# A change to a kernel

A Trainium2 kernel in raw Bass. Each change is traced through the code before it is run; then its result is given, and at the end why.

## The inputs

From the reference program:

~~~python
kernel_name = 'mk_macaron_d1_jaxref_r8_d97eaf'
_drawn_inputs = setup_inputs
def setup_inputs(seed: int=0):
    np.random.seed(seed)
    _w = jnp.asarray
    def _L0_attn_setup():
        import jax, jax.numpy as jnp
        import numpy as np
        HIDDEN = 128
        TILE = 128
        key = jax.random.key(seed)
        ks = jax.random.split(key, 9)
        B, S, D = (2, 512, HIDDEN)
        s = 1.0 / np.sqrt(D)
        return {'batch': jax.random.normal(ks[0], (B, S, D), jnp.float32), 'Wq': jax.random.normal(ks[1], (D, D), jnp.float32) * s, 'bq': jax.random.normal(ks[2], (D,), jnp.float32) * 0.01, 'Wk': jax.random.normal(ks[3], (D, D), jnp.float32) * s, 'bk': jax.random.normal(ks[4], (D,), jnp.float32) * 0.01, 'Wv': jax.random.normal(ks[5], (D, D), jnp.float32) * s, 'bv': jax.random.normal(ks[6], (D,), jnp.float32) * 0.01, 'Wo': jax.random.normal(ks[7], (D, D), jnp.float32) * s, 'bo': jax.random.normal(ks[8], (D,), jnp.float32) * 0.01}
    _L0_attn_in = _L0_attn_setup()
    def _L0_ffn_setup():
        import jax, jax.numpy as jnp
        import numpy as np
        TOP_K = 2
        E = 8
        D = 128
        F = 256
        B, S = (2, 128)
        key = jax.random.key(seed)
        ks = jax.random.split(key, 8)
        sc = 0.02
        return {'x_bsD': jax.random.normal(ks[0], (B, S, D), dtype=jnp.float32), 'router_DE': jax.random.normal(ks[1], (D, E), dtype=jnp.float32) * sc, 'w_in_shared_FD': jax.random.normal(ks[2], (F, D), dtype=jnp.float32) * sc, 'w_out_shared_DF': jax.random.normal(ks[3], (D, F), dtype=jnp.float32) * sc, 'w_swiglu_FD': jax.random.normal(ks[4], (F, D), dtype=jnp.float32) * sc, 'w_in_eDF': jax.random.normal(ks[5], (E, D, F), dtype=jnp.float32) * sc, 'w_swiglu_eDF': jax.random.normal(ks[6], (E, D, F), dtype=jnp.float32) * sc, 'w_out_eFD': jax.random.normal(ks[7], (E, F, D), dtype=jnp.float32) * sc}
    _L0_ffn_in = _L0_ffn_setup()
    _d = {'L0_attn_batch': _L0_attn_in['batch'], 'L0_attn_Wq': _L0_attn_in['Wq'], 'L0_attn_bq': _L0_attn_in['bq'], 'L0_attn_Wk': _L0_attn_in['Wk'], 'L0_attn_bk': _L0_attn_in['bk'], 'L0_attn_Wv': _L0_attn_in['Wv'], 'L0_attn_bv': _L0_attn_in['bv'], 'L0_attn_Wo': _L0_attn_in['Wo'], 'L0_attn_bo': _L0_attn_in['bo'], 'L0_ffn_router_DE': _L0_ffn_in['router_DE'], 'L0_ffn_w_in_shared_FD': _L0_ffn_in['w_in_shared_FD'], 'L0_ffn_w_out_shared_DF': _L0_ffn_in['w_out_shared_DF'], 'L0_ffn_w_swiglu_FD': _L0_ffn_in['w_swiglu_FD'], 'L0_ffn_w_in_eDF': _L0_ffn_in['w_in_eDF'], 'L0_ffn_w_swiglu_eDF': _L0_ffn_in['w_swiglu_eDF'], 'L0_ffn_w_out_eFD': _L0_ffn_in['w_out_eFD']}
    _x0 = _d['L0_attn_batch']
    _d['L0_attn_batch'] = jax.random.normal(jax.random.fold_in(jax.random.key(seed), 1), (16, 512, 128), dtype=_x0.dtype)
    del _x0
    return _d
def setup_inputs(seed=0):
    import zlib
    import numpy as np
    out = dict(_drawn_inputs(seed))
    spreads = {}
    factors = {'L0_attn_bq': 8.0,
     'L0_attn_bk': 8.0,
     'L0_attn_bv': 5.242,
     'L0_attn_bo': 5.433,
     'L0_ffn_router_DE': 8.0,
     'L0_ffn_w_in_shared_FD': 6.836,
     'L0_ffn_w_out_shared_DF': 6.76,
     'L0_ffn_w_swiglu_FD': 6.826,
     'L0_ffn_w_in_eDF': 8.0,
     'L0_ffn_w_swiglu_eDF': 8.0,
     'L0_ffn_w_out_eFD': 8.0}
    for name, (base, spread) in spreads.items():
        noise = np.random.default_rng([zlib.crc32(name.encode()), seed]).standard_normal(out[name].shape)
        drawn = base * np.exp(spread * noise) if base else spread * noise
        out[name] = jnp.asarray(drawn.astype(out[name].dtype))
    for name, factor in factors.items():
        out[name] = (out[name] * factor).astype(out[name].dtype)
    return out
~~~

## The kernel

This version passes the check below. Parts that the changes do not touch are left out, as marked.

~~~python
from contextlib import ExitStack
import concourse.bass as bass
from concourse import mybir
F32 = mybir.dt.float32
F32R = mybir.dt.float32r
BF16 = mybir.dt.bfloat16
I32 = mybir.dt.int32
U32 = mybir.dt.uint32
ACT = mybir.ActivationFunctionType
ALU = mybir.AluOpType
AXX = mybir.AxisListType.X
P = 128
BT = 4
TOPK = 2
EPS = 1e-5
ds = bass.ds
class Steps:
    def __init__(self, eng, sem, n=0):
        self.eng, self.sem, self.n = eng, sem, n
    def did(self, ins):
        ins.then_inc(self.sem, 1)
        self.n += 1
        return ins
    def mark(self):
        return self.sem, self.n
    def settle(self):
        self.eng.wait_ge(self.sem, self.n)
def macaron(nc, batch, wq, bq, wk, bk, wv, bv, wo, bo, router, w_in_sh, w_out_sh, w_sw_sh,
            w_in_e, w_sw_e, w_out_e, out):
    B, S, D = batch.shape
    E, _, F = w_in_e.shape
    N = B * S
    T = N // P
    NB = T // BT
    W = BT * P
    G = S // P
    FC = F // P
    assert D == P and S == W and FC == 2 and E == 8
    CAP = N + 2 * P
    SLOTS = 8
    XB = 10
    NT = TOPK * T // 2 + E - 1
    NW = -(-NT // SLOTS)
# ... lines 44 to 49 stand in the diff
    ROW = D + 2
    PADS = TOPK * N
    SCALE = float(D) ** -0.5
    SENT = BT * TOPK * 16
    RB = 4
    AB = 3
    YBUFS = 4
    EARLY = 3
    WOVEN = 6
    LATE = EARLY + WOVEN
# ... lines 60 to 63 left out
    out_t = out.rearrange("b (j p) d -> p (b j) d", p=P)
    pairs = nc.dram_tensor("pairs", [E * CAP + DUMMY * 2 * P, ROW], F32).ap()
    results = nc.dram_tensor("results", [PADS + (E + DUMMY) * 2 * P, D], F32).ap()
    results_t = results[0:PADS, :].rearrange("(k t p) d -> p k t d", k=TOPK, p=P)
    with ExitStack() as ctx:
        def sb(name, shape, dt=F32, mem=ctx):
            return mem.enter_context(nc.sbuf_tensor(name, shape, dt))
        def sem(name):
            return ctx.enter_context(nc.semaphore(name))
        def sems(name, n):
            return [sem(f"{name}{i}") for i in range(n)]
        bank = [ctx.enter_context(nc.psum_tensor(f"bank{i}", [P, 512], F32)) for i in range(8)]
        X = sb("X", [P, T, D])
# ... lines 77 to 88 left out
        before = sb("before", [P, P], BF16)
# ... lines 90 to 93 left out
        dest = sb("dest", [P, TOPK, T], I32)
# ... lines 95 to 115 left out
        SC = sb("SC", [P, BT, E])
        TOP = sb("TOP", [P, 2, BT, 8])
        TOPI = sb("TOPI", [P, BT, 8], U32)
        TNH = sb("TNH", [P, 2, BT, TOPK])
        HOT = sb("HOT", [P, BT, TOPK, E])
# ... lines 121 to 123 left out
        PICK = sb("PICK", [P, BT, TOPK, E])
        POS = sb("POS", [P, RB, BT, TOPK], U32)
        vec = sem("vector_steps")
        act_s = sem("scalar_steps")
        pool_s = sem("pool_steps")
        k = dict((n, sem(n)) for n in (
# ... lines 130 to 132 left out
            "rank_taken pay1 pay2 placed up0 up1 silu0 silu1 hid0 hid1 down shared_added xt_high weights_high "
            "half_added xs_scaled xs_turned xs_high xs_low e_weights e_up0 e_up1 e_silu e_hid e_down e_out "
            "summed a_added a_stats a_log a_rstd a_shift a_normed a_turned a_copied q_made k_made v_made "
            "q_ready k_ready v_ready weighed updated r_stats r_log r_rstd kept_split combined").split())
        x_loaded = sems("x_loaded", len(GROUPS))
        y_loaded = sems("y_loaded", 2)
        yf_loaded = sems("yf_loaded", YBUFS)
        scattered1 = sems("scattered1_", RB)
        scattered2 = sems("scattered2_", AB)
        xs_loaded = sems("xs_loaded", XB)
        y_sent = sems("y_sent", XB)
        stored = sems("stored", 2)
# ... lines 145 to 151 left out
        def x_block(b):
            return X[:, BT * b:BT * b + BT, :]
        def x_tile(b, j):
            return X[:, BT * b + j:BT * b + j + 1, :]
        def chunk(ap, j):
            return ap[:, j * P:(j + 1) * P]
        block = ctx.enter_context(nc.Block())
        vec_at = [0]
# ... lines 160 to 179 left out
        def dve_top(dve, st, n):
# ... lines 181 to 183 left out
            for j in range(BT):
                ins = dve.max(TOP[:, n % 2, j, :], SC[:, j, :])
            ins.then_inc(k["topped"], 1)
        def dve_pick(dve, st, n):
            dve.wait_ge(k["topped"], n + 1)
            for j in range(BT):
                ins = dve.max_index(TOPI[:, j, :], TOP[:, n % 2, j, :], SC[:, j, :])
# ... lines 191 to 201 left out
            dve.tensor_tensor(CUMB[:, 2:BT, :], CUMB[:, 2:BT, :], CUMB[:, 0:BT - 2, :], ALU.add).then_inc(k["picked"], 1)
        def dve_place(dve, st, n, buf, ranks):
# ... lines 204 to 212 left out
            with nc.allow_low_precision(reason="row numbers: whole, below 2^24"):
                dve.tensor_reduce(POS[:, buf, :, :], PICK[:, :, :, :], AXX, ALU.add).then_inc(k["placed"], 1)
# ... lines 215 to 222 left out
        def dve_table_ends(dve, st, ffn):
            dve.wait_ge(k["rank_taken"], NB * (ffn + 1))
# ... lines 225 to 233 left out
        def dve_table_levels(dve, st):
            tiles = tcnt[:, 1, :]
            total, level, base, which, spare, over = (one_of[:, n:n + 1] for n in range(6))
# ... lines 237 to 275 left out
            dve.scalar_tensor_tensor(out=found[:, 2:3], in0=level, scalar=float(2 * P), in1=which,
                                     op0=ALU.mult, op1=ALU.add).then_inc(k["tabled"], 1)
        def pe_table(pe, ffn, to):
            pe.wait_ge(k["tabled"], ffn + 1)
            pe.transpose(to[0:1, 2 * P:3 * P], found[:, 2:3], ident[:, :])
            pe.transpose(to[0:1, 3 * P:4 * P], found[:, 0:1], ident[:, :]).then_inc(k["table_turned"], 1)
        def dve_table_rows(dve, st, ffn, to):
            dve.wait_ge(k["table_turned"], ffn + 1)
# ... lines 284 to 292 left out
        def sp_pad(sp, ffn):
            sp.wait_ge(k["pads_known"], ffn + 1)
# ... lines 295 to 300 left out
            sp.wait_ge(k["padded"], 16 * E * (ffn + 1))
        with ExitStack() as mem:
            PAY = sb("PAY1", [P, RB, TOPK, BT, ROW], mem=mem)
# ... lines 304 to 317 left out
            ST = sb("ST1", [P, T, 6], mem=mem)
            MV = sb("MV1", [P, T, 2], mem=mem)
# ... lines 320 to 346 left out
            def _(pool):
                st = Steps(pool, pool_s)
                for m, v in ((ident, 0.0), (before, 1.0), (ones, 1.0), (HOTB, 0.0), (eps_c, EPS)):
                    ins = pool.memset(m[tuple(slice(None) for _ in m.shape)], v)
                    if m is not eps_c:
                        st.did(ins)
                ins.then_inc(k["prep_done"], 1)
# ... lines 354 to 464 left out
            def _(dve):
                st = Steps(dve, vec)
                def moments(b):
                    if b in FIRST_OF:
                        dve.wait_ge(x_loaded[FIRST_OF[b]], 16)
                    for j in range(BT):
                        ins = dve.bn_stats(ST[:, BT * b + j, :], x_tile(b, j).rearrange("p a d -> p (a d)"))
                    st.did(ins)
                    st.settle()
                    for j in range(BT):
                        ins = dve.bn_aggr(MV[:, BT * b + j, :], ST[:, BT * b + j, :])
                    ins.then_inc(k["stats1"], 1)
# ... lines 477 to 481 left out
                def norm(b):
# ... lines 483 to 486 left out
                    for j in range(BT):
                        t = BT * b + j
                        ins = dve.tensor_scalar(PAY[:, b % RB, 0, j:j + 1, 0:D], x_tile(b, j), MV[:, t, 0:1],
                                                RST[:, t:t + 1], ALU.subtract, ALU.mult)
                    ins.then_inc(k["normed"], 1)
                def gate(b):
# ... lines 493 to 495 left out
                    dve.tensor_scalar(PAY[:, b % RB, :, :, AT_GATE:AT_GATE + 1],
                                      TNH[:, b % 2, :, :].rearrange("p j c -> p c j").unsqueeze(3),
                                      0.5, 0.5, ALU.mult, ALU.add).then_inc(k["gated"], 1)
# ... lines 499 to 508 left out
                def add(b):
                    dve.wait_ge(k["down"], b + 1)
                    dve.scalar_tensor_tensor(out=x_block(b), in0=bank[6][:, :].rearrange("p (j d) -> p j d", d=D),
                                             scalar=0.5, in1=x_block(b), op0=ALU.mult, op1=ALU.add)\
                       .then_inc(k["shared_added"], 1)
# ... lines 514 to 593 left out
            def _(pe):
# ... lines 595 to 610 left out
                def down(b):
                    pe.wait_ge(k["hid0"], b + 1)
                    pe.wait_ge(k["hid1"], b + 1)
                    if b:
                        pe.wait_ge(k["shared_added"], b)
                    for j in range(BT):
                        for c in range(FC):
                            mm = pe.matmul(chunk(bank[6], j), HID[:, b % 3, c * W + j * P:c * W + (j + 1) * P], WOS[:, c, :],
# ... lines 619 to 663 left out
        def pe_shared(pe, lo, hi, KH, KL, HID):
            for i in range(lo - 1, hi):
                if i + 1 < hi:
                    b = i + 1
                    for c in range(FC):
                        pe.wait_ge(k["kept_split"], b - WOVEN + 1)
                        pe.wait_ge(k[f"hid{c}"], NB - WOVEN + b)
                        for g in range(2):
                            ps = bank[2 + 2 * c + g]
                            w = slice(g * F + c * P, g * F + (c + 1) * P)
                            pe.matmul(ps[:, :], SHL[:, w], KH[:, b % 2, :], start=True, stop=False)
                            pe.matmul(ps[:, :], SHH[:, w], KL[:, b % 2, :], start=False, stop=False)
                            mm = pe.matmul(ps[:, :], SHH[:, w], KH[:, b % 2, :], start=False, stop=True)
                        mm.then_inc(k[f"up{c}"], 1)
                if i >= lo:
                    pe.wait_ge(k["hid0"], NB - WOVEN + i + 1)
                    pe.wait_ge(k["hid1"], NB - WOVEN + i + 1)
                    pe.wait_ge(k["shared_added"], NB - WOVEN + i)
                    for j in range(BT):
                        for c in range(FC):
                            mm = pe.matmul(chunk(bank[6], j), HID[:, i % 2, c * W + j * P:c * W + (j + 1) * P], WOS[:, c, :],
                                           start=(c == 0), stop=(c == FC - 1))
                    mm.then_inc(k["down"], 1)
        def act_kept_high(act, b, lo, KH):
            act.wait_ge(k["xt_copied"], NB + b + 1)
            if b >= lo + 2:
                act.wait_ge(k["up1"], NB - WOVEN + b - 1)
            act.activation(KH[:, b % 2, :], XTR[:, W * b:W * (b + 1)], ACT.Copy).then_inc(k["xt_high"], 1)
        def act_shared(act, lo, hi, KH, SSG):
            for i in range(lo - 2, hi - 1):
                if lo + 2 <= i + 2 < hi:
                    act_kept_high(act, i + 2, lo, KH)
                if i + 1 >= lo:
                    for c in range(FC):
                        act.wait_ge(k[f"up{c}"], NB - WOVEN + i + 2)
                        act.activation(SSG[:, c, :], bank[2 + 2 * c][:, :], ACT.Silu).then_inc(k[f"silu{c}"], 1)
        def dve_shared_step(dve, i, lo, hi, KH, KL, SSG, HID):
            if lo <= i + 2 < hi:
                b = i + 2
                dve.wait_ge(k["xt_high"], NB - WOVEN + b + 1)
                dve.tensor_tensor(KL[:, b % 2, :], XTR[:, W * b:W * (b + 1)], KH[:, b % 2, :].bitcast(F32),
                                  ALU.subtract).then_inc(k["kept_split"], 1)
            if lo <= i + 1 < hi:
                b = i + 1
                for c in range(FC):
                    dve.wait_ge(k[f"silu{c}"], NB - WOVEN + b + 1)
                    dve.tensor_tensor(HID[:, b % 2, c * W:(c + 1) * W], bank[3 + 2 * c][:, :], SSG[:, c, :], ALU.mult)\
                       .then_inc(k[f"hid{c}"], 1)
            if lo <= i < hi:
                dve.wait_ge(k["down"], NB - WOVEN + i + 1)
                dve.scalar_tensor_tensor(out=x_block(i), in0=bank[6][:, :].rearrange("p (j d) -> p j d", d=D),
                                         scalar=0.5, in1=x_block(i), op0=ALU.mult, op1=ALU.add)\
                   .then_inc(k["shared_added"], 1)
        def experts(ffn):
            done = NT * ffn
            with ExitStack() as own:
                mem = ctx if ffn else own
                XS = sb(f"XS{ffn}", [P, XB, 2, ROW], mem=mem)
                YO = sb(f"YO{ffn}", [P, XB, 2, D], mem=mem)
                XG = sb(f"XG{ffn}", [P, 2, 2, D], mem=mem)
                XSH = sb(f"XSH{ffn}", [P, 2, 2 * P], F32R, mem=mem)
                XSL = sb(f"XSL{ffn}", [P, 2, 2 * P], F32R, mem=mem)
                WX = sb(f"WX{ffn}", [P, 2, 2, 2 * F], F32R, mem=mem)
                SG = sb(f"SG{ffn}", [P, 2, FC * 2 * P], mem=mem)
                HT = sb(f"HT{ffn}", [P, 2, FC * 2 * P], mem=mem)
                halves = 2 * WOVEN if ffn else 0
                ALL = NT + halves
                past = NT * ffn
                gap = NT / (halves + 1)
                tile_at, half_at = [], []
                for i in range(NT):
                    if len(half_at) < halves and i >= gap * (len(half_at) + 1):
                        half_at.append(len(tile_at))
                        tile_at.append(None)
                    tile_at.append(i)
                def is_half(n):
                    return tile_at[n] is None
                def halves_to(n):
                    return half_at.index(n) + 1
                def half_of(n):
                    return EARLY + half_at.index(n) // 2, half_at.index(n) % 2
# ... lines 745 to 750 stand in the diff
                    return (done + i) // XB
                class Numbers:
                    def __init__(self, eng, name):
                        self.eng = eng
                        self.words = [eng.alloc_register(f"{name}_word{ffn}_{i}") for i in range(2)]
                        self.numbers = [eng.alloc_register(f"{name}_expert{ffn}_{i}") for i in range(4)]
# ... lines 757 to 762 left out
                    def ahead(self, i):
# ... lines 764 to 766 left out
                    def expert(self, i):
                        return self.eng.snap(self.numbers[i % 4], min_val=0, max_val=E - 1)
                @block.vector
# ... lines 770 to 775 stand in the diff
                        dve.tensor_copy(WX[:, n % 2, :, :].rearrange("p h f -> p (h f)"),
                                        WE[:, ds(e * 4 * F, 4 * F)]).then_inc(k["e_weights"], 1)
                    def product(n):
# ... lines 779 to 782 left out
                    def low(n):
                        dve.wait_ge(k["xs_high"], past + n + 1)
                        x = half_x(n) if is_half(n) else bank[tile_at[n] % 2][:, 0:2 * P]
                        dve.tensor_tensor(XSL[:, n % 2, :], x, XSH[:, n % 2, :].bitcast(F32),
                                          ALU.subtract).then_inc(k["xs_low"], 1)
                    def half_add(n):
# ... lines 789 to 791 left out
                        dve.scalar_tensor_tensor(out=half, in0=bank[6 + n % 2][:, 0:2 * D].rearrange("p (j d) -> p j d", d=D),
                                                 scalar=0.5, in1=half, op0=ALU.mult, op1=ALU.add)\
                           .then_inc(k["half_added"], 1)
                    no.ahead(0)
                    dve.wait_ge(xs_loaded[slot(0)], 16 * (turns(0) + 1))
                    weights(0)
# ... lines 798 to 803 stand in the diff
                            low(i + 2)
                            if i + 2 and not is_half(i + 2):
                                weights(i + 2)
                        elif ffn and i == ALL - 2:
# ... lines 808 to 813 stand in the diff
                        u = slot(i)
                        pool.wait_ge(k["e_out"], done + i + 1)
                        for j in range(2):
# ... lines 817 to 822 stand in the diff
                    sp.wait_ge(k["table_done"], ffn + 1)
                    for r in range(NW):
                        sp.reg_load(rows, row_of[0:1, r * SLOTS:(r + 1) * SLOTS])
                        if r == 0:
                            sp.wait_ge(k["shared_added"], NB + EARLY if ffn else NB)
                            sent = scattered2 if ffn else scattered1
                            for n, s in enumerate(sent):
                                sp.wait_ge(s, SENT * len(range(n, NB, len(sent))))
                        for u in range(min(SLOTS, NT - r * SLOTS)):
                            row = sp.snap(rows[u], min_val=0, max_val=E * CAP + (DUMMY - 1) * 2 * P)
                            i = r * SLOTS + u
                            if turns(i):
# ... lines 835 to 840 stand in the diff
                        if j == 0:
                            act.wait_ge(xs_loaded[slot(i)], 16 * (turns(i) + 1))
                        act.activation(XG[:, i % 2, j, :], XS[:, slot(i), j, 0:D], ACT.Copy,
                                       scale=XS[:, slot(i), j, AT_GATE:AT_GATE + 1]).then_inc(k["xs_scaled"], 1)
                    def high(n):
                        if is_half(n):
                            b, h = half_of(n)
                            act.wait_ge(k["xt_copied"], NB * ffn + b + 1)
# ... lines 849 to 851 left out
                        else:
                            i = tile_at[n]
                            act.wait_ge(k["xs_turned"], done + i + 1)
                            act.activation(XSH[:, n % 2, :], bank[i % 2][:, 0:2 * P], ACT.Copy).then_inc(k["xs_high"], 1)
                    def send(n):
                        i = tile_at[n]
                        act.wait_ge(k["e_down"], past + n + 1)
                        if turns(i):
                            act.wait_ge(y_sent[slot(i)], 32 * turns(i))
                        act.activation(YO[:, slot(i), :, :].rearrange("p j d -> p (j d)"), bank[6 + n % 2][:, 0:2 * D],
# ... lines 862 to 864 left out
                    for i in range(-2, ALL + 1):
# ... lines 866 to 869 left out
                        if gated:
                            scale(tile_at[i + 3], 0)
                        if i + 2 < ALL:
                            high(i + 2)
                        elif ffn and i < ALL:
                            act_kept_high(act, LATE + i + 2 - ALL, LATE, KH)
                        if gated:
                            scale(tile_at[i + 3], 1)
# ... lines 878 to 880 left out
                def _(pe):
                    pe.wait_ge(k["table_done"], ffn + 1)
                    no = Numbers(pe, "pe")
                    def up(n):
# ... lines 885 to 888 left out
                        else:
                            pe.wait_ge(k["e_weights"], done + tile_at[n] + 1)
# ... lines 891 to 899 left out
                    def turn(n):
                        i = tile_at[n]
# ... lines 902 to 905 left out
                    def down(n):
                        e = None if is_half(n) else no.expert(tile_at[n])
                        pe.wait_ge(k["e_hid"], past + n + 1)
                        if n >= 2 and is_half(n - 2):
                            pe.wait_ge(k["half_added"], halves_to(n - 2))
                        elif n >= 2:
                            pe.wait_ge(k["e_out"], done + tile_at[n - 2] + 1)
# ... lines 913 to 919 left out
                    no.ahead(0)
                    for i in range(-2, ALL + 1):
                        if 0 <= i < ALL:
                            up(i)
                            if i + 1 < ALL and not is_half(i + 1):
                                no.ahead(tile_at[i + 1])
                        if i + 2 < ALL and not is_half(i + 2):
# ... lines 927 to 936 stand in the diff
            KT = sb("KT", [P, 2, W], mem=mem)
            V = sb("V", [P, 2, G, D], mem=mem)
            PR = sb("PR", [P, 2, BT, W], mem=mem)
            PT = sb("PT", [P, 2, W], mem=mem)
            NM = sb("NM", [P, 2, BT, G], mem=mem)
            SUM = sb("SUM", [P, 2, BT, G], mem=mem)
            WR = sb("WR", [P, BT, G], mem=mem)
# ... lines 944 to 951 stand in the diff
            SR = sb("SR", [P, BT, 6], mem=mem)
            MR = sb("MR", [P, 4, BT, 2], mem=mem)
# ... lines 954 to 961 stand in the diff
            @block.sync
# ... lines 963 to 985 stand in the diff
                        pool.wait_ge(k["normed"], NB + b + 1)
                        pool.tensor_copy(PAY[:, b % AB, :, :, AT_DEST:AT_DEST + 1].bitcast(I32),
                                         dest[:, :, BT * b:BT * b + BT].unsqueeze(3))
                    pool.tensor_copy(PAY[:, b % AB, 1, half, 0:D], PAY[:, b % AB, 0, half, 0:D])\
                        .then_inc(k["pay2"], 1)
                def scatter(b, j):
                    if j == 0:
                        pool.wait_ge(k["gated"], NB + b + 1)
                        pool.wait_ge(k["placed"], NB + b + 1)
                    if j % 2 == 0:
                        pool.wait_ge(k["pay2"], 2 * b + j // 2 + 1)
# ... lines 997 to 1029 stand in the diff
                                             op0=ALU.mult, op1=ALU.mult).then_inc(k["a_shift"], 1)
                def maximum(b, a):
                    dve.wait_ge(s_made[a], b + 1)
                    dve.tensor_reduce(NM[:, b % 2, a, :], bank[4 + a % 2][:, :].rearrange("p (g c) -> p g c", c=P),
                                      AXX, ALU.max, negate=True).then_inc(m_ready[a], 1)
                def weigh(b):
# ... lines 1036 to 1042 left out
                    st.did(dve.tensor_reduce(WN[:, :, :], WS[:, :, :].unsqueeze(2), AXX, ALU.add))
                    st.settle()
                    st.did(dve.scalar_tensor_tensor(out=WS[:, :, :], in0=WN[:, :, :].to_broadcast([P, BT, G]), scalar=1e-6,
                                                    in1=sm, op0=ALU.add, op1=ALU.mult))
# ... lines 1047 to 1054 left out
                def update(b):
                    for a in range(BT):
                        dve.wait_ge(av_made[a], b + 1)
                    dve.tensor_tensor(x_block(b), bank[2][:, :].rearrange("p (j d) -> p j d", d=D), x_block(b), ALU.add)\
                       .then_inc(k["updated"], 1)
                def moments_r(b):
                    dve.wait_ge(k["updated"], b + 1)
                    for j in range(BT):
                        ins = dve.bn_stats(SR[:, j, :], x_tile(b, j).rearrange("p a d -> p (a d)"))
                    st.did(ins)
                    st.settle()
                    for j in range(BT):
                        ins = dve.bn_aggr(MR[:, b % 4, j, :], SR[:, j, :])
                    ins.then_inc(k["r_stats"], 1)
                def norm(b):
# ... lines 1070 to 1072 left out
                    for j in range(BT):
                        ins = dve.scalar_tensor_tensor(out=PAY[:, b % AB, 0, j:j + 1, 0:D], in0=x_tile(b, j),
# ... lines 1075 to 1077 left out
                    ins.then_inc(k["normed"], 1)
# ... lines 1079 to 1082 left out
                def gate(b):
                    dve.wait_ge(k["gate_raw"], NB + b + 1)
                    st.did(dve.tensor_scalar(GE[:, b % 2, :, :], GE[:, b % 2, :, :], 1.0, None, ALU.add))
# ... lines 1086 to 1090 left out
                def early_low(b):
                    dve.wait_ge(k["xt_high"], NB + b + 1)
                    dve.tensor_tensor(KL[:, b, :], XTR[:, W * b:W * (b + 1)], KH[:, b, :].bitcast(F32),
                                      ALU.subtract).then_inc(k["kept_split"], 1)
                def early_product(b, c):
                    dve.wait_ge(k[f"silu{c}"], NB + b + 1)
                    dve.tensor_tensor(HID[:, b % 2, c * W:(c + 1) * W], bank[EARLY_BANKS[c][1]][:, :], SSG[:, c, :],
                                      ALU.mult).then_inc(k[f"hid{c}"], 1)
                def early_add(b):
                    dve.wait_ge(k["down"], NB + b + 1)
                    dve.scalar_tensor_tensor(out=x_block(b), in0=bank[7][:, :].rearrange("p (j d) -> p j d", d=D),
# ... lines 1102 to 1109 stand in the diff
                    if 0 <= i < NB:
                        maximum(i, 1)
                    if 0 <= i - 3 < NB:
# ... lines 1113 to 1148 left out
                vec_at[0] = st.n
            @block.scalar
            def _(act):
                act.preload_act_table_set("natural_log_exp_and_others")
                def deviation_a(b):
                    act.wait_ge(k["a_stats"], b + 1)
                    act.activation(LA[:, :], MA[:, b % 4, :, 1], ACT.Ln, bias=eps_c[:, :]).then_inc(k["a_log"], 1)
# ... lines 1156 to 1159 left out
                def normalise(b):
# ... lines 1161 to 1163 left out
                    for j in range(BT):
                        ins = act.activation(AN[:, b % 2, j, :], X[:, BT * b + j, :], ACT.Identity,
                                             bias=NA[:, b % 4, j:j + 1], scale=RA[:, b % 4, j:j + 1])
                    ins.then_inc(k["a_normed"], 1)
# ... lines 1168 to 1191 left out
                def exps(b, a):
# ... lines 1193 to 1195 left out
                    for g in range(G):
                        ins = act.activation(PR[:, b % 2, a, g * P:(g + 1) * P], chunk(bank[4 + a % 2], g),
                                             ACT.Exp, bias=NM[:, b % 2, a, g:g + 1],
                                             accum_out=SUM[:, b % 2, a, g:g + 1])
                    ins.then_inc(probs_ready[a], 1)
                def copy_probs(b, a):
# ... lines 1202 to 1204 left out
                    elif b:
# ... lines 1206 to 1214 left out
                def copy_kept(b):
                    act.wait_ge(k["xt_turned"], NB + b + 1)
                    act.activation(XTR[:, W * b:W * (b + 1)], bank[3][:, :], ACT.Copy).then_inc(k["xt_copied"], 1)
                def gate(b):
# ... lines 1219 to 1221 left out
                    act.activation(GE[:, b % 2, :, :], TOP[:, b % 2, :, 0:TOPK], ACT.Exp, scale=-1.0)\
                       .then_inc(k["gate_raw"], 1)
                def early_high(b):
                    act.wait_ge(k["xt_copied"], NB + b + 1)
                    act.activation(KH[:, b, :], XTR[:, W * b:W * (b + 1)], ACT.Copy).then_inc(k["xt_high"], 1)
# ... lines 1227 to 1269 left out
            def _(pe):
# ... lines 1271 to 1281 left out
                def key(b):
# ... lines 1283 to 1285 left out
                    elif b >= 2:
                        pe.wait_ge(k["v_ready"], b - 1)
                    elif b:
# ... lines 1289 to 1303 left out
                def score(b, a):
# ... lines 1305 to 1308 left out
                    elif b:
# ... lines 1310 to 1312 left out
                def turn_probs(b, a):
# ... lines 1314 to 1316 left out
                    elif b:
# ... lines 1318 to 1339 left out
                def route(b):
                    pe_score(pe, NB + b, XTR[:, W * b:W * (b + 1)])
                def rank(b):
                    pe_rank(pe, NB + b, bank[1])
                def early_up(b, c):
                    pe.wait_ge(k["kept_split"], b + 1)
                    pe.wait_ge(k[f"hid{c}"], NB + b)
                    for g in range(2):
                        ps = bank[EARLY_BANKS[c][g]]
                        w = slice(g * F + c * P, g * F + (c + 1) * P)
                        pe.matmul(ps[:, :], SHL[:, w], KH[:, b, :], start=True, stop=False)
                        pe.matmul(ps[:, :], SHH[:, w], KL[:, b, :], start=False, stop=False)
                        mm = pe.matmul(ps[:, :], SHH[:, w], KH[:, b, :], start=False, stop=True)
                    mm.then_inc(k[f"up{c}"], 1)
                def early_down(b):
                    pe.wait_ge(k["hid0"], NB + b + 1)
                    pe.wait_ge(k["hid1"], NB + b + 1)
                    pe.wait_ge(k["shared_added"], NB + b)
                    for j in range(BT):
                        for c in range(FC):
                            mm = pe.matmul(chunk(bank[7], j), HID[:, b % 2, c * W + j * P:c * W + (j + 1) * P], WOS[:, c, :],
# ... lines 1361 to 1406 left out
                early_up(2, 0)
                early_up(2, 1)
                early_down(1)
# ... lines 1410 to 1442 stand in the diff
            @block.scalar
            def _(act):
# ... lines 1445 to 1463 stand in the diff
        "L0_ffn_w_swiglu_FD", "L0_ffn_w_in_eDF", "L0_ffn_w_swiglu_eDF", "L0_ffn_w_out_eFD"]
def kernel(**inputs):
    import numpy as np
# ... lines 1467 to 1479 left out
~~~

## The check

Each version is built for the chip and then run in the instruction-level simulator with its race detector on. The run must end, and the outputs must be finite and agree with the reference within bounds. A version can fail by a data race, a semaphore race, a deadlock, NaN or inf, wrong values, a read of memory that it has not written, or a refusal by the build. The simulator fills memory that was never written with NaN and refuses most reads of bytes that still belong to an earlier tile.

## Change 1, to the kernel above

~~~diff
--- before.py
+++ after.py
@@ -44,6 +44,8 @@
     NTAB = NW * SLOTS
     DUMMY = 8
     LV = N // (2 * P)
+    PER = 2 * E
+    AHEAD = 4
     assert NTAB <= P
     assert NTAB - TOPK * T // 2 <= DUMMY
     AT_DEST, AT_GATE = D, D + 1
@@ -745,6 +747,11 @@
                 def half_x(n):
                     b, h = half_of(n)
                     return XTR[:, W * b + 2 * P * h:W * b + 2 * P * (h + 1)]
+                arrived = {PER * (b + 1) - 1 + XB: b for b in range(AHEAD)}
+                summed_at = {PER * (b + 1) + 4: b for b in range(AHEAD)}
+                used_at = {PER * (b + 1) + 12: b for b in range(AHEAD - 1)}
+                stored_at = {PER * (b + 2) + XB + 6: b for b in range(2)}
+                assert max(summed_at) < NT and max(used_at) < NT and PER * AHEAD <= NT
                 def slot(i):
                     return (done + i) % XB
                 def turns(i):
@@ -770,6 +777,7 @@
                 def _(dve):
                     dve.wait_ge(k["table_done"], ffn + 1)
                     no = Numbers(dve, "dve")
+                    st = Steps(dve, vec, vec_at[0])
                     def weights(n):
                         i = tile_at[n]
                         e = no.expert(i)
@@ -798,6 +806,10 @@
                     for i in range(-2, ALL):
                         if 0 <= i:
                             product(i)
+                            if tile_at[i] in used_at and ffn:
+                                dve_results(dve, used_at[tile_at[i]])
+                            elif tile_at[i] in used_at:
+                                dve_moments(dve, st, used_at[tile_at[i]])
                         if i + 3 < ALL and not is_half(i + 3):
                             no.ahead(tile_at[i + 3])
                         if i + 2 < ALL:
@@ -808,6 +820,7 @@
                             dve_shared_step(dve, LATE - 2, LATE, NB, KH, KL, None, None)
                         if 0 <= i - 1 and is_half(i - 1):
                             half_add(i - 1)
+                    vec_at[0] = st.n
                 @block.gpsimd
                 def _(pool):
                     for i in range(NT):
@@ -817,6 +830,11 @@
                             pool.indirect_dma_start(
                                 results, bass.IndirectOffsetOnAxis(ap=XS[:, u, j, AT_DEST:AT_DEST + 1].bitcast(U32), axis=0),
                                 YO[:, u, j, :], None).then_inc(y_sent[u], 16)
+                        if i in summed_at and ffn:
+                            pool_sum(pool, summed_at[i])
+                        elif i in summed_at:
+                            pool_total(pool, summed_at[i])
+                            pool_added(pool, summed_at[i])
                 @block.sync
                 def _(sp):
                     rows = [sp.alloc_register(f"row{ffn}_{i}") for i in range(SLOTS)]
@@ -835,6 +853,18 @@
                                 sp.wait_ge(y_sent[slot(i)], 32 * turns(i))
                             sp.dma_start(XS[:, slot(i), :, :], pairs[ds(row, 2 * P), :].rearrange("(j p) r -> p j r", p=P))\
                                 .then_inc(xs_loaded[slot(i)], 16)
+                            if i in arrived and ffn:
+                                sp_results(sp, arrived[i])
+                            elif i in arrived:
+                                sp_rows(sp, arrived[i])
+                            if i in stored_at and ffn:
+                                sp_store(sp, stored_at[i])
+                    for i in range(NT - XB, PER * AHEAD):
+                        sp.wait_ge(y_sent[slot(i)], 32 * (turns(i) + 1))
+                    if ffn:
+                        sp_results(sp, AHEAD - 1)
+                    else:
+                        sp_rows(sp, AHEAD - 1)
                 @block.scalar
                 def _(act):
                     def scale(i, j):
@@ -927,10 +957,38 @@
                             turn(i + 2)
                         if 0 <= i - 1 < ALL:
                             down(i - 1)
+        front = ctx.enter_context(ExitStack())
+        Y2 = sb("Y2", [P, 2, TOPK, BT, D], mem=front)
+        SA = sb("SA", [P, BT, 6], mem=front)
+        MA = sb("MA", [P, 4, BT, 2], mem=front)
+        def sp_rows(sp, b):
+            if b >= 2:
+                sp.wait_ge(k["a_added"], b - 1)
+            for c in range(TOPK):
+                sp.dma_start(Y2[:, b % 2, c, :, :], results_t[:, c, BT * b:BT * b + BT, :])\
+                    .then_inc(y_loaded[b % 2], 16)
+        def pool_total(pool, b):
+            pool.wait_ge(y_loaded[b % 2], 32 * (b // 2 + 1))
+            pool.tensor_tensor(Y2[:, b % 2, 0, :, :], Y2[:, b % 2, 0, :, :], Y2[:, b % 2, 1, :, :], ALU.add)\
+                .then_inc(k["summed"], 1)
+        def pool_added(pool, b):
+            pool.wait_ge(k["summed"], b + 1)
+            pool.tensor_tensor(x_block(b), x_block(b), Y2[:, b % 2, 0, :, :], ALU.add)\
+                .then_inc(k["a_added"], 1)
+        def dve_moments(dve, st, b):
+            dve.wait_ge(k["a_added"], b + 1)
+            for j in range(BT):
+                ins = dve.bn_stats(SA[:, j, :], x_tile(b, j).rearrange("p a d -> p (a d)"))
+            st.did(ins)
+            st.settle()
+            for j in range(BT):
+                ins = dve.bn_aggr(MA[:, b % 4, j, :], SA[:, j, :])
+            ins.then_inc(k["a_stats"], 1)
         experts(0)
-        with ExitStack() as mem:
+        with front, ExitStack() as mem:
             PAY = sb("PAY2", [P, AB, TOPK, BT, ROW], mem=mem)
-            Y2 = sb("Y2", [P, 2, TOPK, BT, D], mem=mem)
+            KH = sb("KHa", [P, EARLY, W], F32R, mem=mem)
+            KL = sb("KLa", [P, EARLY, W], F32R, mem=mem)
             AN = sb("AN", [P, 2, BT, D], mem=mem)
             AXT = sb("AXT", [P, 2, W], mem=mem)
             QT = sb("QT", [P, 2, W], mem=mem)
@@ -944,8 +1002,6 @@
             WS = sb("WS", [P, BT, G], mem=mem)
             WN = sb("WN", [P, BT, 1], mem=mem)
             WG = sb("WG", [P, BT, G], mem=mem)
-            SA = sb("SA", [P, BT, 6], mem=mem)
-            MA = sb("MA", [P, 4, BT, 2], mem=mem)
             LA = sb("LA", [P, BT], mem=mem)
             RA = sb("RA", [P, 4, BT], mem=mem)
             NA = sb("NA", [P, 4, BT], mem=mem)
@@ -954,8 +1010,6 @@
             LR = sb("LR", [P, BT], mem=mem)
             RR = sb("RR", [P, 4, BT], mem=mem)
             GE = sb("GE", [P, 2, BT, TOPK], mem=mem)
-            KH = sb("KHa", [P, EARLY, W], F32R, mem=mem)
-            KL = sb("KLa", [P, EARLY, W], F32R, mem=mem)
             SSG = sb("SSGa", [P, FC, W], mem=mem)
             EARLY_BANKS = ((4, 5), (0, 6))
             HID = Y2[:, :, :, :, :].rearrange("p b c j d -> p b (c j d)")
@@ -963,23 +1017,11 @@
             def _(sp):
                 for u, s in enumerate(y_sent):
                     sp.wait_ge(s, 32 * len(range(u, NT, XB)))
-                for b in range(NB):
-                    if b >= 2:
-                        sp.wait_ge(k["a_added"], b - 1)
-                    for c in range(TOPK):
-                        sp.dma_start(Y2[:, b % 2, c, :, :], results_t[:, c, BT * b:BT * b + BT, :])\
-                            .then_inc(y_loaded[b % 2], 16)
+                for b in range(AHEAD, NB):
+                    sp_rows(sp, b)
                 sp_pad(sp, 1)
             @block.gpsimd
             def _(pool):
-                def total(b):
-                    pool.wait_ge(y_loaded[b % 2], 32 * (b // 2 + 1))
-                    pool.tensor_tensor(Y2[:, b % 2, 0, :, :], Y2[:, b % 2, 0, :, :], Y2[:, b % 2, 1, :, :], ALU.add)\
-                        .then_inc(k["summed"], 1)
-                def added(b):
-                    pool.wait_ge(k["summed"], b + 1)
-                    pool.tensor_tensor(x_block(b), x_block(b), Y2[:, b % 2, 0, :, :], ALU.add)\
-                        .then_inc(k["a_added"], 1)
                 def second(b, h):
                     half = slice(h * BT // 2, (h + 1) * BT // 2)
                     if h == 0:
@@ -997,33 +1039,24 @@
                     for c in range(TOPK):
                         pool.indirect_dma_start(pairs, bass.IndirectOffsetOnAxis(ap=POS[:, b % AB, j, c:c + 1], axis=0),
                                                 PAY[:, b % AB, c, j, :], None).then_inc(scattered2[b % AB], 16)
-                for i in range(-8, NB):
+                for i in range(AHEAD - 8, NB):
                     if 0 <= i < NB:
                         second(i, 0)
                         scatter(i, 0)
                     if 0 <= i + 8 < NB:
-                        total(i + 8)
+                        pool_total(pool, i + 8)
                     if 0 <= i < NB:
                         scatter(i, 1)
                         second(i, 1)
                         scatter(i, 2)
                     if 0 <= i + 8 < NB:
-                        added(i + 8)
+                        pool_added(pool, i + 8)
                     if 0 <= i < NB:
                         scatter(i, 3)
             @block.vector
             def _(dve):
                 st = Steps(dve, vec, vec_at[0])
                 dve.wait_ge(k["table_done"], 1)
-                def moments_a(b):
-                    dve.wait_ge(k["a_added"], b + 1)
-                    for j in range(BT):
-                        ins = dve.bn_stats(SA[:, j, :], x_tile(b, j).rearrange("p a d -> p (a d)"))
-                    st.did(ins)
-                    st.settle()
-                    for j in range(BT):
-                        ins = dve.bn_aggr(MA[:, b % 4, j, :], SA[:, j, :])
-                    ins.then_inc(k["a_stats"], 1)
                 def shift(b):
                     dve.wait_ge(k["a_rstd"], b + 1)
                     dve.scalar_tensor_tensor(out=NA[:, b % 4, :], in0=MA[:, b % 4, :, 0], scalar=-1.0, in1=RA[:, b % 4, :],
@@ -1102,8 +1135,8 @@
                                              scalar=0.5, in1=x_block(b), op0=ALU.mult, op1=ALU.add)\
                        .then_inc(k["shared_added"], 1)
                 for i in range(-3, NB + 3):
-                    if 0 <= i + 3 < NB:
-                        moments_a(i + 3)
+                    if AHEAD - 1 <= i + 3 < NB:
+                        dve_moments(dve, st, i + 3)
                     if 0 <= i - 1 < NB:
                         weigh(i - 1)
                         scale(i - 1, 0)
@@ -1410,33 +1443,47 @@
                 early_down(2)
         KH = sb("KHf", [P, 2, W], F32R)
         KL = sb("KLf", [P, 2, W], F32R)
+        YF = sb("YF", [P, YBUFS, TOPK, BT, D])
+        def sp_results(sp, b):
+            if b >= YBUFS:
+                sp.wait_ge(k["combined"], b - YBUFS + 1)
+            for c in range(TOPK):
+                sp.dma_start(YF[:, b % YBUFS, c, :, :], results_t[:, c, BT * b:BT * b + BT, :])\
+                    .then_inc(yf_loaded[b % YBUFS], 16)
+        def sp_store(sp, b):
+            sp.wait_ge(k["combined"], b + 1)
+            sp.dma_start(out_t[:, BT * b:BT * (b + 1), :], x_block(b)).then_inc(stored[(b + 1) % 2], 16)
+        def pool_sum(pool, b):
+            pool.wait_ge(yf_loaded[b % YBUFS], 32 * (b // YBUFS + 1))
+            pool.tensor_tensor(YF[:, b % YBUFS, 0, :, :], YF[:, b % YBUFS, 0, :, :], YF[:, b % YBUFS, 1, :, :],
+                               ALU.add).then_inc(k["summed"], 1)
+        def dve_results(dve, b):
+            dve.wait_ge(k["summed"], NB + b + 1)
+            if b >= LATE:
+                dve.wait_ge(k["shared_added"], NB - WOVEN + b + 1)
+            elif b >= EARLY:
+                dve.wait_ge(k["half_added"], 2 * (b - EARLY + 1))
+            dve.tensor_tensor(x_block(b), x_block(b), YF[:, b % YBUFS, 0, :, :], ALU.add)\
+               .then_inc(k["combined"], 1)
         experts(1)
         with ExitStack() as mem:
-            YF = sb("YF", [P, YBUFS, TOPK, BT, D], mem=mem)
             SSG = sb("SSGf", [P, FC, W], mem=mem)
             HID = sb("HIDf", [P, 2, FC * W], mem=mem)
             @block.sync
             def _(sp):
                 for u, s in enumerate(y_sent):
                     sp.wait_ge(s, 32 * len(range(u, 2 * NT, XB)))
-                for b in range(NB + 3):
+                for b in range(AHEAD, NB + 3):
                     if b < NB:
-                        if b >= YBUFS:
-                            sp.wait_ge(k["combined"], b - YBUFS + 1)
-                        for c in range(TOPK):
-                            sp.dma_start(YF[:, b % YBUFS, c, :, :], results_t[:, c, BT * b:BT * b + BT, :])\
-                                .then_inc(yf_loaded[b % YBUFS], 16)
-                    if b >= 3:
-                        sp.wait_ge(k["combined"], b - 2)
-                        sp.dma_start(out_t[:, BT * (b - 3):BT * (b - 2), :], x_block(b - 3)).then_inc(stored[b % 2], 16)
+                        sp_results(sp, b)
+                    if b >= 5:
+                        sp_store(sp, b - 3)
                 for s in stored:
                     sp.wait_ge(s, 16 * NB // 2)
             @block.gpsimd
             def _(pool):
-                for b in range(NB):
-                    pool.wait_ge(yf_loaded[b % YBUFS], 32 * (b // YBUFS + 1))
-                    pool.tensor_tensor(YF[:, b % YBUFS, 0, :, :], YF[:, b % YBUFS, 0, :, :], YF[:, b % YBUFS, 1, :, :],
-                                       ALU.add).then_inc(k["summed"], 1)
+                for b in range(AHEAD, NB):
+                    pool_sum(pool, b)
             @block.tensor
             def _(pe):
                 pe_shared(pe, LATE, NB, KH, KL, HID)
@@ -1445,19 +1492,11 @@
                 act_shared(act, LATE, NB, KH, SSG)
             @block.vector
             def _(dve):
-                def results_added(b):
-                    dve.wait_ge(k["summed"], NB + b + 1)
-                    if b >= LATE:
-                        dve.wait_ge(k["shared_added"], NB - WOVEN + b + 1)
-                    elif b >= EARLY:
-                        dve.wait_ge(k["half_added"], 2 * (b - EARLY + 1))
-                    dve.tensor_tensor(x_block(b), x_block(b), YF[:, b % YBUFS, 0, :, :], ALU.add)\
-                       .then_inc(k["combined"], 1)
-                ahead = 0
+                ahead = AHEAD - 1
                 for i in range(LATE - 1, NB):
                     dve_shared_step(dve, i, LATE, NB, KH, KL, SSG, HID)
-                    while ahead < NB and (ahead < LATE or ahead <= i) and (ahead < 3 * (i - LATE) or i == NB - 1):
-                        results_added(ahead)
+                    while ahead < NB and (ahead < LATE or ahead <= i) and (ahead < AHEAD + 2 * (i - LATE) or i == NB - 1):
+                        dve_results(dve, ahead)
                         ahead += 1
 _INS = ["L0_attn_batch", "L0_attn_Wq", "L0_attn_bq", "L0_attn_Wk", "L0_attn_bk", "L0_attn_Wv", "L0_attn_bv",
         "L0_attn_Wo", "L0_attn_bo", "L0_ffn_router_DE", "L0_ffn_w_in_shared_FD", "L0_ffn_w_out_shared_DF",
~~~

### Trace

1. Hunks in order.
 - Constants `PER = 2 * E` and `AHEAD = 4`.
 - Dicts `arrived`, `summed_at`, `used_at`, `stored_at`, with an assert.
 - The vector part of `experts` gets a `Steps` on `vec` and calls `dve_moments` or `dve_results`.
 - gpsimd gets `pool_total`/`pool_added` or `pool_sum`; sync gets `sp_rows`, `sp_results`, `sp_store` and a tail of `y_sent` waits.
 - `Y2`, `SA`, `MA` move to `front`, allocated before `experts(0)`; `KHa`, `KLa` move behind `PAY2`.
 - The middle phase starts at block 4 for loads and sums, and at block 3 for moments.
 - `YF` moves before `experts(1)`; the final loops start at `AHEAD` or `AHEAD - 1`.

2. Sizes. N = 8192, T = 64, NB = 16, NT = 64 + 7 = 71, PER = 16. `arrived` = {25:0, 41:1, 57:2, 73:3}; `summed_at` = {20, 36, 52, 68}; `used_at` = {28:0, 44:1, 60:2}; `stored_at` = {48:0, 64:1}. The assert reads 68 < 71, 60 < 71, 64 <= 71 and holds. Key 73 is never reached, so block 3 is taken after the loop by `sp_rows(sp, AHEAD - 1)`.

3. Are block 0's results complete at tile 25? A token picks two distinct experts, so blocks 0..b give any expert at most 512(b+1) rows, which is 2(b+1) tiles of 256. Eight experts make 16(b+1) tiles, if the table lists tiles level by level. `found[:, 2:3]` is `level * 2P + which`, in `dve_table_levels`, which fits that order; the lines that compute `level` are left out. At i = 25, `sp.wait_ge(y_sent[slot(i)], 32 * turns(i))` covers tile 15, and trips 10..24 covered tiles 0..14. At 41 and 57 the tiles through 31 and 47 are covered. After the loop tiles through 60 are covered, and `range(61, 64)` adds the rest. For ffn 1, slot(61) = 132 % 10 = 2, turns 13, wait 448; tile 132 is the last user of slot 2. The counts match.

4. Do reads of `results` meet other scatters in flight? Later tiles write other rows, because each (choice, token) has one row, and padding goes past `PADS`. The bytes are disjoint. Whether the race detector follows actual addresses of an indirect write is not printed; by bytes nothing conflicts.

5. Deadlock in ffn 0. Pool sends tile 20, then waits for `y_loaded[0]` >= 32, issued by SP at i = 25. SP needs tile 15 there, already sent. Pool at 36 needs SP at 41 (tile 31). Pool at 52 needs SP at 57 (tile 47) and `a_added` >= 1, made at 20. Pool at 68 needs SP past its loop (tiles 60 and 61..63) and `a_added` >= 2, made at 36. DVE at 28 waits for `a_added` >= 1, which needs Pool at tile 20, long produced. At 44 and 60 the pattern repeats. No cycle.

6. Semaphores. `y_loaded[0]` gets block 2 only after `a_added` >= 1, hence after the wait for 32. `vec`: `Steps(dve, vec, vec_at[0])` resumes and stores `st.n`, and the middle phase reads it again. `bn_stats` to `bn_aggr` has `st.settle()`, which matters because the Trainium skill's VectorE page says the drain does not make a same-engine read-after-write safe.

7. X. `pool_added(0)` writes a block that `add(0)` wrote earlier; SP waited for `shared_added` >= 16 before any load, and that reaches Pool through `y_loaded`. `experts(0)` has no halves, so nothing there but `pool_added` and `dve_moments` reads X. DVE reads it after `a_added`.

8. Does early `a_added` let the middle phase write into experts(0) memory? From the end of `MA`, the old bytes are XS 0-10400, YO to 20640, XG to 22688, XSH to 24736, XSL to 26784, WX to 34976, SG to 39072, HT to 43168. The new ones are PAY2 0-12480, KHa to 18624, KLa to 24768, AN to 28864, AXT to 32960, QT to 37056, KT to 41152, V to 45248.

9. `normalise(0)` may now write AN before all `y_sent` arrive. AN starts at 24768, above YO's end at 20640, so it meets XSL and WX only. Act has by then waited for the last `e_down`, so PE has finished both, and SG and HT too. QT, KT and V follow from AN through waits.

10. PAY2, KHa and KLa do lie on XS and YO, which the last scatters read. DVE reaches `weigh(0)` at i = 1, after `dve_moments(dve, st, 4)` in the same trip. That needs `a_added` >= 5, hence `sp_rows(4)`, which follows SP's waits for every `y_sent`. The update, norm and early split of block 0 depend on `weigh(0)`. Pool's `second(0, 0)` follows `pool_total(4)` onward. The new position of KHa closes this overlap.

11. Y2 (8192 bytes) before experts(0) lies on PAY1 (4·2·4·130·4 = 16640), if that is first in its phase. SP has waited all `scattered1`. XS0 now falls on PAY1's second half and on the start of the next phase-1 buffer, which is unprinted; `shared_added` 16 implies all up, hid and down reads, and `table_done` implies all ranks.

12. MA slots 0..3 hold blocks 0..3; block 4 reuses slot 0 at i = 1, as before the change. SA is reused by DVE alone, and between two uses DVE passes waits that follow from its own later increments (those of `product` in `experts(0)`, that of `shift` in the middle phase).

13. Space. The middle phase has the same total. The last phase still holds XS1 and the rest in `ctx` plus YF, SSGf and HIDf: same sum. `with front, ExitStack() as mem` closes `mem` first, then `front`.

14. experts(1). KHf 0-4096 and KLf to 8192 lie on Y2/HID; YF 8192-24576 lies on SA, MA, PAY2 and the start of KHa; XS1 to 34976 lies on the rest of KHa, KLa and the start of AN. SP waits for `shared_added` >= 19 and all `scattered2` first, so early ups, downs and scatters are done. `summed` starts at 16, and `dve_results(0)` waits for 17. Blocks 0..2 are below EARLY and their early adds are finished. `tile_at[i]` of None is in no dict.

15. Stores. SP at 48 waits for `combined` >= 1 (DVE tile 28); at 64 for 2 (tile 44). Tail: b = 4 loads only, b = 5 stores block 2, b = 18 stores 15. Blocks 0 and 1 use `stored[1]` and `stored[0]`; eight each gives 128.

16. Final DVE loop: `ahead` = 3; i = 9 takes 3, i = 10 takes 4 and 5, i = 11 takes 6 and 7, i = 12 takes 8 and 9, i = 15 takes 14 and 15. Loading b needs `combined` >= b - 3, and the earlier store b - 4 needs the same. No cycle. Block 9 waits for `shared_added` >= 20, that is 19 + 1, correct.

17. Forecast: a pass. The riskiest new access is the read of `results` while later tiles scatter, closed by `sp.wait_ge(y_sent[slot(i)], 32 * turns(i))` with PER = 16. What remains is the level order in left-out table lines and the detector's view of indirect writes.

Verdict before the run: it passes the check (chance of passing: 84 in 100).

### Result

The version passed the check. It also gave the right result on a Trainium2 chip.

## Why change 1 passed

A near version failed with a data race:

~~~text
RaceCondition: Single-core race (core 0)
WRITE(AN) without proper synchronization with prior op READ(YO0) that updates y_sent2 to 208, but this WRITE only waited on y_sent2 >= 192. The prior op is SDMA packets on SWDGE queue 0 (qPoolDynamic) engines 0,1,2,3,4,5,6,7,8,9,10,11,12,13,14,15 (#252 on engine 0).
Prior Instruction I-4371 :  PL DMACopy out=[dt.float32@results_set:[[128, 20480], [1, 128]]] in=[dt.float32@YO0_set+512:[[2560, 128], [1, 128]], dt.uint32@XS0_set+648:[[2600, 128], [1, 1]], R[Pool_last_index_4369]] queue=qPoolDynamic mode=Copy oob_is_err=True cce_op=AluOpType.bypass single_packet=False ant_dge_precooked=False  update:S[y_sent2]+=16
[cut]
~~~

From that version to this one:

~~~diff
--- before.py
+++ after.py
@@ -988,4 +988,6 @@
         with front, ExitStack() as mem:
             PAY = sb("PAY2", [P, AB, TOPK, BT, ROW], mem=mem)
+            KH = sb("KHa", [P, EARLY, W], F32R, mem=mem)
+            KL = sb("KLa", [P, EARLY, W], F32R, mem=mem)
             AN = sb("AN", [P, 2, BT, D], mem=mem)
             AXT = sb("AXT", [P, 2, W], mem=mem)
@@ -1009,6 +1011,4 @@
             RR = sb("RR", [P, 4, BT], mem=mem)
             GE = sb("GE", [P, 2, BT, TOPK], mem=mem)
-            KH = sb("KHa", [P, EARLY, W], F32R, mem=mem)
-            KL = sb("KLa", [P, EARLY, W], F32R, mem=mem)
             SSG = sb("SSGa", [P, FC, W], mem=mem)
             EARLY_BANKS = ((4, 5), (0, 6))
~~~

The delicate place is the scalar engine's early write of `AN`. Blocks 0 to 3 can now be summed inside `experts(0)`, so `a_added` no longer implies that every expert scatter has finished. Counted from the end of `MA`, `XS0` fills bytes 0 to 10400 and `YO0` fills 10400 to 20640.

In the near version `AN` followed `PAY2` at byte 12480. The message's `YO0_set+512` is slot 2, from byte 12448, so its first half, 12448 to 12960, reaches into `AN`. A `y_sent2` of 208 is 192 + 16, the first scatter of tile 62. The observed wait of 192 likely comes from `act.wait_ge(y_sent[slot(i)], 32 * turns(i))`, which permits `YO` reuse but does not cover tile 62's own reads. The message names `AN` but no writing instruction.

Here `KHa` and `KLa`, 6144 bytes each, stand between, and `AN` starts at 24768, past `YO0`. `PAY2`, `KHa` and `KLa` still overlie the scatter sources. Their writes hang on `weigh(0)`, which follows `dve_moments(dve, st, 4)`. That step needs block 4's load, which sync issues only after `sp.wait_ge(s, 32 * len(range(u, NT, XB)))` for all slots.

The rule comes from the code and the message: a compute engine may write a buffer laid on a DMA source only once that DMA is known to be complete, here by its full completion count.

The trace in hindsight. The forecast was right. The last sentence of step 10 is misplaced: the new position of `KHa` keeps `AN` off `YO`, which is step 9's matter, while the overlap that step 10 describes is made safe by the waits. Steps 8 to 10 decide it: they lay out the bytes, place `AN` at 24768 above `YO` at 20640, and trace the `PAY2`, `KHa` and `KLa` writes to block 4's sum. Step 17 ranks the `results` read as riskiest, while the near failure was the overlap of `AN` with `YO` that step 9 rules out. Step 3's level order rested on left-out table lines, and step 4 left the detector's view of indirect writes open. The pass settles that the detector accepts these reads, and that the tile order is good enough for the tested inputs. Step 13 did not add up the `experts(0)` phase, which grows by 8416 bytes. It ends at 51584 from the base, below the middle phase, where `PR` alone ends at 70048 from the base.

To carry over. When work of the next phase is pulled ahead of a phase's last scatters, lay out both phases in bytes. For each early-written buffer, check that it misses the scatter sources or that its writer follows their full completion counts.
